# Three graph layers with neighbour means, layer norm, PReLU and a residual

A Trainium2 kernel in raw Bass, and a series of changes to it. Each change is traced through the code, then its result is given.

The kernel runs three layers over units of up to two 128-row tiles, and each engine has its own program that walks the same unit order. TensorE transposes node rows, sums edge messages through comparison matrices and accumulates both products with `start=False` in two alternating `ps_z` buffers, each of which holds one PSUM bank per tile. ScalarE copies the centred bias into `ps_z` ahead of the products, copies the transposes out and squares the results, while VectorE applies norm and PReLU and GpSimd gathers rows by index. Weights and biases are centred beforehand, so the norm needs only the sum of squares. All order between engines, and between dependent VectorE instructions, comes from counted semaphores such as `filled`, `z_ready`, `gained` and `taken`.

## The inputs

The reference program's inputs, by name, type and shape:

~~~text
x: float32 [20000, 512]
src: int32 [5000]
dst: int32 [5000]
L0_gnn_Wl0: float32 [512, 512]
L0_gnn_bl0: float32 [512]
L0_gnn_Wr0: float32 [512, 512]
L0_gnn_g0: float32 [512]
L0_gnn_b0: float32 [512]
L0_gnn_Wl1: float32 [512, 512]
L0_gnn_bl1: float32 [512]
L0_gnn_Wr1: float32 [512, 512]
L0_gnn_g1: float32 [512]
L0_gnn_b1: float32 [512]
L0_gnn_Wl2: float32 [512, 512]
L0_gnn_bl2: float32 [512]
L0_gnn_Wr2: float32 [512, 512]
L0_gnn_g2: float32 [512]
L0_gnn_b2: float32 [512]
L0_gnn_a_prelu: float32 [1]
~~~

## The kernel

This version passes the check below. Parts that the changes do not touch are left out, as marked.

~~~python
from contextlib import ExitStack
import numpy as np
import concourse.bass as bass
from concourse import mybir
P = 128
ALU = mybir.AluOpType
ACT = mybir.ActivationFunctionType
F32 = mybir.dt.float32
F32R = mybir.dt.float32r
BF16 = mybir.dt.bfloat16
I32 = mybir.dt.int32
L = 3
EPS = 1e-5
FAR = 65536.0
APART = 1048576.0
EDGES = P - 1
def reach(eng, sem, count):
    if count > 0:
        eng.wait_ge(sem, count)
def build_program(nc, x, wT, bl, g, b, a_prelu, ident_in, const_in, edge_cols_in, edge_last_in, edge_rows_in,
                  edge_no_in, out):
    N, D = x.shape
    KC = D // P
    ET = edge_cols_in.shape[2]
    EP = ET * P
    NT = -(-(N + ET) // P)
    assert D == 512 and ET % 2 == 0 and NT > ET and N < 2 ** 15
    edge_units = [(t, t + 1) for t in range(0, ET, 2)]
    plain_units = [tuple(range(t, min(t + 2, NT))) for t in range(ET, NT, 2)]
    UL = len(edge_units) + len(plain_units)
    UNITS = L * UL
    LEAD = len(plain_units) - 2 * len(edge_units) + 1
    assert LEAD >= 20
    ORDER = plain_units[:LEAD]
    for i, tiles in enumerate(edge_units):
        ORDER += [tiles, *plain_units[LEAD + 2 * i:min(LEAD + 2 * i + 2, len(plain_units) - 1)]]
    ORDER += plain_units[-1:]
    assert len(ORDER) == UL
    AHEAD = [sum(len(t) for t in ORDER[:i]) for i in range(UL)]
    EDGE_AT = [l * UL + ORDER.index(tiles) for l in range(L) for tiles in edge_units]
    def here(no):
        l, pos = divmod(no, UL)
        return l == 0 or l == L - 1 and pos % 2 == 0
    class Unit:
        def __init__(self, no):
            self.no = no
# ... lines 47 to 53 left out
            self.ahead = NT * self.l + AHEAD[self.pos]
            self.upto = self.ahead + self.n
            self.r2, self.r3 = no % 2, no % 3
            self.here = here(no)
            self.shifts = len([n for n in range(no + 1) if here(n) == self.here])
            self.eno = len(edge_units) * self.l + self.tiles[0] // 2
            self.ring, self.lap = self.pos % OB, self.pos // OB
            self.o_ahead, self.o_upto = self.ahead - NT * (L - 1), self.upto - NT * (L - 1)
    def uses(ring, n, below):
        return len(range(ring, below, n))
    h_dram = [nc.dram_tensor(f"h{l + 1}_scratch", [NT * P, D], F32).ap() for l in range(L - 1)]
    xp_dram = nc.dram_tensor("x_by_slot", [NT * P, D], F32).ap()
    node_dram = nc.dram_tensor("node_of_rank", [EP, 1], I32).ap()
    slot_dram = nc.dram_tensor("slot_of_node", [NT * P, 1], I32).ap()
    rowtab_dram = nc.dram_tensor("edge_row_table", [ET, 2 * P], F32).ap()
    with ExitStack() as ctx:
        def sb(name, shape, dt=F32, where=ctx):
            return where.enter_context(nc.sbuf_tensor(name, shape, dt))
        def sem(name):
            return ctx.enter_context(nc.semaphore(name))
        OB = 6
        wide = [P, KC, D]
        w_sb = [None] * (2 * L)
        for w in range(2, 2 * L):
            w_sb[w] = sb(f"w{w}", wide)
        stage = sb("stage", wide)
        w_neg = sb("w_neg", [P, KC])
        ident = sb("ident", [P, P])
        const = sb("const", [P, const_in.shape[1]])
        gain = sb("gain", [P, L, D])
        shift = sb("shift", [P, L, D])
        bias_rows = sb("bias_rows", [P, L, D])
        nought = sb("nought", [P, D], F32R)
        bias_neg = sb("bias_neg", [P, L])
        ones_full = sb("ones_full", [P, P], F32R)
        slope = sb("slope", [P, 1])
        sign = sb("sign", [P, 1])
        minus_half = sb("minus_half", [P, 4])
        eps = sb("eps", [P, 1])
        hin = [sb(f"hin{i}", [P, 2, D]) for i in range(3)]
        hT = [sb(f"hT{i}", [P, 2, KC, P]) for i in range(2)]
        y = [sb(f"y{i}", [P, 2, D]) for i in range(2)]
        hout = [sb(f"hout{i}", [P, 2, D]) for i in range(3)]
        junk = [sb(f"junk{i}", [P, D]) for i in range(2)]
        ssq = [sb(f"ssq{i}", [P, 4]) for i in range(2)]
        veps = [sb(f"veps{i}", [P, 4]) for i in range(2)]
        rstd = [sb(f"rstd{i}", [P, 4]) for i in range(2)]
        osum = [sb(f"osum{i}", [P, 2]) for i in range(OB)]
        oneg = [sb(f"oneg{i}", [P, 2]) for i in range(OB)]
        omove = [sb(f"omove{i}", [P, 2]) for i in range(OB)]
        msg = [sb(f"msg{i}", [P, D]) for i in range(2)]
        rowtab = sb("rowtab", [P, 2, 2, P])
        same = [sb(f"same{i}", [P, P]) for i in range(2)]
        over = [sb(f"over{i}", [P, P]) for i in range(2)]
        sumT = [sb(f"sumT{i}", [P, KC, P]) for i in range(2)]
        edge_cols = sb("edge_cols", [P, 3, ET], I32)
        node_get = sb("node_get", [P, NT], I32)
        node_put = sb("node_put", [P, NT], I32)
        src_slot = sb("src_slot", [P, ET], I32)
        slot_int = sb("slot_int", [P, ET], I32)
        rank_row = sb("rank_row", [P, ET], I32)
        node_found = sb("node_found", [P, ET], I32)
        dcol = sb("dcol", [P, ET])
        ncol = sb("ncol", [P, ET])
        dlast = sb("dlast", [P, ET])
        is_end = sb("is_end", [P, ET])
# ... lines 120 to 130 left out
        HB = 3
        room = sumT[0][:].rearrange("p k n -> p (k n)").bitcast(BF16)
        HW = NT + 1 + P
# ... lines 134 to 147 left out
        TRI, TILE_ROW, PLACE_ROW = 0, P, P + NT + 1
        EDGE_NO, SLOT_NO, DEAD = 2 * P + NT + 1, 2 * P + NT + 1 + ET, 2 * P + 2 * NT + 1 + ET
# ... lines 150 to 158 left out
        ps_t = ctx.enter_context(nc.psum_tensor("ps_t", [P, 2, D], F32))
        ps_z = [ctx.enter_context(nc.psum_tensor(f"ps_z{i}", [P, 2, D], F32)) for i in range(2)]
        ps_s = [ctx.enter_context(nc.psum_tensor(f"ps_s{i}", [P, D], F32)) for i in range(2)]
# ... lines 162 to 165 left out
        W_SLOT = {1: 3, 2: 24, 3: 32, 4: 40, 5: 48}
        W_DIAG = (2, 4)
        BATCH = 8
        BATCHES = -(-ET // BATCH)
        KNOWN_SLOT = [EDGE_AT[BATCH // 2 * b] - 4 for b in range(BATCHES)]
        EARLY, HALF = 18, 11
        NODE_SLOT = [2 + t if t < EARLY else EDGE_AT[(t - EARLY) // 2] + 1 + t % 2 for t in range(ET)]
        PLACES = EDGE_AT[1:HALF] + [T + i for T in EDGE_AT[HALF:len(edge_units)] for i in range(3)] + [UL, UL + 1, UL + 2]
        PUT_SLOT = PLACES[:ET]
        COUNT_SLOT = 0
        COUNTS_A_SLOT = 3
        TABLE_SLOT = COUNT_SLOT + 1 + -(-ET // COUNTS_A_SLOT)
        SRC_AHEAD = 6
        assert all(NODE_SLOT[t] < KNOWN_SLOT[t // BATCH] < PUT_SLOT[t] for t in range(ET)) and TABLE_SLOT + 3 < LEAD - 1 and PUT_SLOT[0] > TABLE_SLOT + 4
        assert len(PUT_SLOT) == ET and PUT_SLOT[-1] + 2 < EDGE_AT[len(edge_units)] - SRC_AHEAD
        def stats(T):
            last, old = Unit(T - 1), Unit(T - 4)
            if old.exists and old.l < L - 1:
                old = Unit(-1)
            return last, old, slice(0 if last.exists else 2, 4 if old.exists else 2)
        ident_in_sem, const_in_sem = sem("ident_in_sem"), sem("const_in_sem")
        cols_in, rows_in, affine_in, bias_in = sem("cols_in"), sem("rows_in"), sem("affine_in"), sem("bias_in")
        stage_in, w_mean, w_moved, w_diag, w_signed = (
            sem("stage_in"), sem("w_mean"), sem("w_moved"), sem("w_diag"), sem("w_signed"))
        bias_mean, bias_moved, seeded, filled = sem("bias_mean"), sem("bias_moved"), sem("seeded"), sem("filled")
        ready, prep, small, row_step = sem("ready"), sem("prep"), sem("small"), sem("row_step")
        split_out, counted, count_read = sem("split_out"), sem("counted"), sem("count_read")
# ... lines 193 to 201 left out
        squared, veps_done, rstd_done = sem("squared"), sem("veps_done"), sem("rstd_done")
        gained, shifted, shifted_here, h_done, affine_signed = (
            sem("gained"), sem("shifted"), sem("shifted_here"), sem("h_done"), sem("affine_signed"))
        rt_in = sem("rt_in")
        m_in = [sem(f"m_in{j}") for j in range(2)]
# ... lines 207 to 211 left out
        def rows(dram, u):
            return dram[P * u.tiles[0]:P * (u.tiles[0] + u.n), :].rearrange("(j p) d -> p j d", p=P)
        def sync_program(sp):
            def load_weight(w):
                if w == 1:
                    sp.wait_ge(turned, 1)
                if w > 0:
                    sp.wait_ge(w_moved, KC * w)
                sp.dma_start(stage[:], wT[w].rearrange("(c p) k -> p c k", p=P)).then_inc(stage_in, 16)
            def spread(vector, count):
                return vector.rearrange("(a d) -> a d", a=1).to_broadcast([count, vector.shape[0]])
            def store_x(u):
                if u.l > 0:
                    return
                for j in range(u.n):
                    sp.wait_ge(x_in[u.r3][j], 16 * (u.no // 3 + 1))
                sp.dma_start(rows(xp_dram, u), hin[u.r3][:, 0:u.n, :]).then_inc(xp_stored[u.r3], 16)
            def load_h(u):
                if u.l == 0:
                    return
                source = u.no - UL
                sp.wait_ge(turned, u.no - 2)
                sp.wait_ge(h_stored[source % 3], 16 * (source // 3 + 1))
                if u.no - 3 < UL:
                    sp.wait_ge(xp_stored[u.r3], 16 * uses(u.r3, 3, UL))
                sp.dma_start(hin[u.r3][:, 0:u.n, :], rows(h_dram[u.l - 1], u)).then_inc(h_in[u.r3], 16)
            def load_rowtab(u):
                if not u.edge:
                    return
                if u.eno == 0:
                    sp.wait_ge(rowtab_stored, 16)
                reach(sp, e_same, 2 * u.eno)
                t = u.tiles[0]
                pair = rowtab_dram[t:t + 2, :].rearrange("(a t) c -> a (t c)", a=1)
                sp.dma_start(rowtab[:].rearrange("p j c e -> p (j c e)"),
                             pair.to_broadcast([P, 4 * P])).then_inc(rt_in, 16)
            def store_h(u):
                if u.l == L - 1:
                    return
                sp.wait_ge(h_done, u.no + 1)
                sp.dma_start(rows(h_dram[u.l], u), hout[u.r3][:, 0:u.n, :]).then_inc(h_stored[u.r3], 16)
            def load_residual(u):
                if u.l < L - 1:
                    return
                if u.pos == 0:
                    sp.wait_ge(z_ready, NT)
                    for r in range(3):
                        sp.wait_ge(xp_stored[r], 16 * uses(r, 3, UL))
                for j in range(2):
                    reach(sp, o_put[u.ring][j], 16 * u.lap)
                sp.dma_start(o_sb[u.ring][:, 0:u.n, :], rows(xp_dram, u)).then_inc(xr_in[u.ring], 16)
# ... lines 263 to 269 left out
            for l in range(L):
                sp.dma_start(bias_rows[:, l, :], spread(bl[l], P)).then_inc(bias_in, 16)
            sp.dma_start(slope[:], spread(a_prelu, P)).then_inc(affine_in, 16)
            for l in range(L):
# ... lines 274 to 279 left out
            for T in range(-5, UNITS + 3):
                for stage_, ahead in ((store_x, 2), (load_h, 3), (load_residual, -1), (load_rowtab, 5), (store_h, -3)):
                    u = Unit(T + ahead)
                    if u.exists:
                        stage_(u)
# ... lines 285 to 293 left out
        def tensor_program(pe):
            def count_signs(i):
                pe.wait_ge(split_out, i + 1)
                begin, end = i % ET == 0, i % ET == ET - 1
                pe.matmul(signs_a, ones_short[:], tiles_above[i % HB], start=begin, stop=end)
                pe.matmul(signs_b, places_from[i % HB], tiles_above[i % HB], start=begin, stop=end).then_inc(counted, 1)
            def count_tile(i):
                pe.wait_ge(split_out, i + 1)
                above, from_ = tiles_above[i % HB], places_from[i % HB]
                begin, end = i == 0, i == ET - 1
                pe.matmul(count_a, ones_short[:], above[:, 0:NT], start=begin, stop=False)
                pe.matmul(count_a, from_, above[:, 1:NT + 1], start=False, stop=end)
                pe.matmul(count_b, from_, above[:, 0:NT], start=begin, stop=end).then_inc(counted, 1)
            def turn(u):
                if u.l == 0:
                    for j in range(u.n):
                        pe.wait_ge(x_in[u.r3][j], 16 * (u.no // 3 + 1))
                else:
                    pe.wait_ge(h_in[u.r3], 16 * (u.no // 3 + 1 - uses(u.r3, 3, UL)))
                reach(pe, taken, u.no)
                for j in range(u.n):
                    for k in range(KC):
                        mm = pe.transpose(ps_t[:, j, k * P:(k + 1) * P], hin[u.r3][:, j, k * P:(k + 1) * P], ident[:])
                mm.then_inc(turned, 1)
            def sum_messages(u, j):
                if not u.edge:
                    return
                if u.eno == 0:
                    pe.wait_ge(table_done, 3)
                pe.wait_ge(e_same, 2 * u.eno + j + 1)
                pe.wait_ge(m_in[j], 16 * (u.eno + 1))
                reach(pe, e_carry, 2 * u.eno + j - 1)
                for k in range(KC):
                    mm = pe.matmul(ps_s[j][:, k * P:(k + 1) * P], msg[j][:, k * P:(k + 1) * P], same[j][:],
                                   start=True, stop=True)
                mm.then_inc(e_summed, 1)
            def product(acc, a, w, stop):
                for k in range(KC):
                    mm = pe.matmul(acc, a[:, k, :], w_sb[w][:, k, :], start=False, skip_group_check=True,
                                   stop=stop and k == KC - 1)
                return mm
            def product_self(u, j):
                if j >= u.n:
                    return
                if j == 0:
                    pe.wait_ge(taken, u.no + 1)
                    if u.pos == 0:
                        pe.wait_ge(w_moved, KC * (2 * u.l + 1))
                pe.wait_ge(filled, u.ahead + j + 1)
                mm = product(ps_z[u.r2][:, j, :], hT[u.r2][:, j], 2 * u.l, not u.edge)
                if not u.edge:
                    mm.then_inc(z_ready, 1)
            def product_mean(u, j):
                if not u.edge:
                    return
                if u.tiles[0] == 0 and j == 0:
                    pe.wait_ge(w_moved, KC * (2 * u.l + 2))
                pe.wait_ge(e_carry, 2 * u.eno + j + 1)
                product(ps_z[u.r2][:, j, :], sumT[j], 2 * u.l + 1, True).then_inc(z_ready, 1)
            def turn_table(parts):
                for j, (t0, t1) in enumerate(parts):
                    mm = pe.transpose(ps_s[0][0:t1 - t0, j * P:(j + 1) * P], table[:, t0:t1], ident[:])
                mm.then_inc(table_turned, 1)
            pe.wait_ge(ready, 1)
            for acc in ps_z:
                for j in range(2):
                    mm = pe.matmul(acc[:, j, :], ones_full[:], nought[:], start=True, stop=True)
            mm.then_inc(seeded, 1)
            pe.wait_ge(const_in_sem, 16)
            pe.wait_ge(ident_in_sem, 16)
            pe.wait_ge(prep, 3)
            pe.matmul(ends_ahead, tri, is_end[:], start=True, stop=True)
            pe.matmul(ends_in_all, ones_full[:].bitcast(F32), is_end[:], start=True, stop=True).then_inc(small, 1)
            for i in range(ET):
                count_tile(i)
            pe.wait_ge(count_read, 1)
            turn_table([(0, ET)])
            pe.wait_ge(row_step, 4)
            pe.transpose(last_runs, run[:, P - 1:P], ident[0:ET, 0:ET]).then_inc(small, 1)
            pe.wait_ge(row_step, 5)
            pe.transpose(ahead_turned, runs_ahead[0:1, 0:ET], ident[0:1, 0:1]).then_inc(small, 1)
            for T in range(-1, UNITS):
                ahead, u = Unit(T + 1), Unit(T)
                if ahead.exists:
                    turn(ahead)
# ... lines 379 to 397 left out
        def scalar_program(act):
            def center(w, c):
                act.wait_ge(stage_in, 16 * (w + 1))
                if w > 0:
                    act.wait_ge(squared, Unit(W_SLOT[w] + c).ahead)
                reach(act, w_signed, w - 1)
                nc.scalar.activation(junk[0][:], stage[:, c, :], ACT.Identity, scale=-1.0 / D,
                                     accum_out=w_neg[:, c:c + 1]).then_inc(w_mean, 1)
                act.wait_ge(w_mean, KC * w + c + 1)
                nc.scalar.activation(w_sb[w][:, c, :], stage[:, c, :], ACT.Identity,
                                     bias=w_neg[:, c:c + 1]).then_inc(w_moved, 1)
            def center_bias(l):
                rows_, mean = bias_rows[:, l, :], bias_neg[:, l:l + 1]
                nc.scalar.activation(junk[0][:], rows_, ACT.Identity, scale=-1.0 / D, accum_out=mean).then_inc(bias_mean, 1)
                act.wait_ge(bias_mean, l + 1)
                nc.scalar.activation(rows_, rows_, ACT.Identity, bias=mean).then_inc(bias_moved, 1)
            def take(u):
                act.wait_ge(turned, u.no + 1)
                reach(act, z_ready, Unit(u.no - 2).upto if u.no >= 2 else 0)
                nc.scalar.copy(hT[u.r2][:, 0:u.n].rearrange("p j k n -> p (j k n)"),
                               ps_t[:, 0:u.n, :].rearrange("p j d -> p (j d)")).then_inc(taken, 1)
            def square(u, j):
                if j >= u.n:
                    return
                act.wait_ge(z_ready, u.ahead + j + 1)
                reach(act, veps_done, u.no - 1)
                reach(act, squared, Unit(u.no - 1).ahead + j + 1 if u.no > 0 else 0)
                nc.scalar.activation(junk[j][:], ps_z[u.r2][:, j, :], ACT.Square,
                                     accum_out=ssq[u.r2][:, j:j + 1]).then_inc(squared, 1)
            def variance(T):
                last, old, at = stats(T)
                if last.exists:
                    act.wait_ge(squared, last.upto)
                if old.exists:
                    act.wait_ge(o_squared, old.o_upto)
                reach(act, rstd_done, T - 2)
                nc.scalar.activation(veps[(T - 1) % 2][:, at], ssq[(T - 1) % 2][:, at], ACT.Identity, scale=1.0 / D,
                                     bias=eps[:, 0:1]).then_inc(veps_done, 1)
            def fill(u, j):
                if j >= u.n:
                    return
                if u.no >= 2:
                    before = Unit(u.no - 2)
                    act.wait_ge(gained, min(before.ahead + j + 1, before.upto))
                nc.scalar.copy(ps_z[u.r2][:, j, :], bias_rows[:, u.l, :]).then_inc(filled, 1)
            def sign_tile(t):
                i = ET + t
                act.wait_ge(counted, i - HB + 1)
                nc.scalar.activation(tiles_above[i % HB], tile_row, ACT.Sign, bias=key_hi[1][:, t:t + 1])
                nc.scalar.activation(places_from[i % HB], place_row, ACT.Sign,
                                     bias=key_lo[1][:, t:t + 1]).then_inc(split_out, 1)
            def out_square(u, j):
                if u.l < L - 1 or j >= u.n:
                    return
                act.wait_ge(o_mean, u.pos + 1)
                if u.pos == 0:
                    act.wait_ge(w_moved, 2 * L * KC)
                reach(act, veps_done, u.no + 2)
                nc.scalar.activation(stage[:, 2 * u.r2 + j, :], o_sb[u.ring][:, j, :], ACT.Square, bias=oneg[u.ring][:, j:j + 1],
                                     accum_out=ssq[(u.no + 3) % 2][:, 2 + j:3 + j]).then_inc(o_squared, 1)
            def out_norm(u, j):
                if u.l < L - 1 or j >= u.n:
                    return
                act.wait_ge(o_move, u.pos + 1)
                nc.scalar.activation(o_sb[u.ring][:, j, :], o_sb[u.ring][:, j, :], ACT.Identity,
                                     scale=rstd[(u.no + 3) % 2][:, 2 + j:3 + j], bias=omove[u.ring][:, j:j + 1]).then_inc(o_done, 1)
            for c in range(KC):
                center(0, c)
            act.wait_ge(bias_in, 16 * L)
            for l in range(L):
                center_bias(l)
            act.wait_ge(bias_moved, L)
            act.wait_ge(seeded, 1)
            for T in range(-1, UNITS + 4):
                last, ahead, u = Unit(T - 1), Unit(T + 1), Unit(T)
                if last.exists:
                    square(last, 1)
                if 0 < T < UNITS + 4:
                    variance(T)
                if ahead.exists:
                    take(ahead)
                old = Unit(T - 4)
                if old.exists:
                    out_norm(old, 0)
                    out_norm(old, 1)
                if ahead.exists:
                    fill(ahead, 0)
                old = Unit(T - 3)
                if old.exists:
                    out_square(old, 0)
# ... lines 488 to 500 left out
        def gpsimd_program(pool):
            def add_diagonal(w):
                pool.wait_ge(stage_in, 16 * (w + 1))
                pool.wait_ge(ident_in_sem, 16)
                for c in range(KC):
                    diag = stage[:, c, c * P:(c + 1) * P]
                    ins = nc.gpsimd.tensor_tensor(diag, diag, ident[:], ALU.add)
                ins.then_inc(w_diag, 1)
            def gather_x(u):
                if u.l > 0:
                    return
                reach(pool, turned, u.no - 2)
                reach(pool, xp_stored[u.r3], 16 * (u.no // 3))
                if u.edge:
                    pool.wait_ge(nodes_known, 2 + u.tiles[-1] // BATCH)
                for j, t in enumerate(u.tiles):
                    pool.indirect_dma_start(hin[u.r3][:, j, :], None, x,
                                            bass.IndirectOffsetOnAxis(node_get[:, t:t + 1], 0)).then_inc(x_in[u.r3][j], 16)
            def find_source(u):
                if not u.edge or u.l != 1:
                    return
                if u.tiles[0] == 0:
                    pool.wait_ge(slots_put, 16 * ET)
                for t in u.tiles:
                    pool.indirect_dma_start(src_slot[:, t:t + 1], None, slot_dram,
                                            bass.IndirectOffsetOnAxis(edge_cols[:, 2, t:t + 1], 0)).then_inc(src_found, 16)
            def gather_messages(u):
# ... lines 528 to 535 left out
                for j, t in enumerate(u.tiles):
                    index = edge_cols[:, 2, t:t + 1] if u.l == 0 else src_slot[:, t:t + 1]
                    pool.indirect_dma_start(msg[j][:], None, x if u.l == 0 else h_dram[u.l - 1],
                                            bass.IndirectOffsetOnAxis(index, 0)).then_inc(m_in[j], 16)
            def root(T):
                last, old, at = stats(T)
                pool.wait_ge(veps_done, T)
                before, old_before, _ = stats(T - 2)
                if before.exists:
                    pool.wait_ge(gained, before.upto)
                if old_before.exists:
                    pool.wait_ge(o_done, old_before.o_upto)
# ... lines 548 to 553 left out
            def add_shift(u):
                if u.here:
                    return
                if u.shifts == 1:
                    pool.wait_ge(affine_signed, 1)
                pool.wait_ge(gained, u.upto)
                moved = shift[:, u.l:u.l + 1, :].to_broadcast([P, u.n, D])
                nc.gpsimd.tensor_tensor(y[u.r2][:, 0:u.n, :], y[u.r2][:, 0:u.n, :], moved, ALU.add).then_inc(shifted, 1)
            def put_out(u):
                if u.l < L - 1:
                    return
                for j, t in enumerate(u.tiles):
                    pool.wait_ge(o_done, u.o_ahead + j + 1)
                    pool.indirect_dma_start(out, bass.IndirectOffsetOnAxis(node_put[:, t:t + 1], 0),
                                            o_sb[u.ring][:, j, :], None,
                                            bounds_check=N - 1, oob_is_err=False).then_inc(o_put[u.ring][j], 16)
            pool.wait_ge(nodes_known, 1)
            pool.wait_ge(cols_in, 16)
            for T in range(-3, UNITS + 6):
                last = Unit(T - 1)
                if 0 < T < UNITS + 4:
                    root(T)
                old = Unit(T - 5)
                if old.exists:
                    put_out(old)
                for stage_, ahead in ((gather_x, 3), (gather_messages, 3), (find_source, SRC_AHEAD)):
                    u = Unit(T + ahead)
                    if u.exists:
                        stage_(u)
                for t in range(ET):
# ... lines 584 to 588 left out
                    if T == PUT_SLOT[t]:
# ... lines 590 to 593 left out
                        pool.indirect_dma_start(slot_dram, bass.IndirectOffsetOnAxis(node_put[:, t:t + 1], 0),
                                                slot_int[:, t:t + 1], None,
                                                bounds_check=N - 1, oob_is_err=False).then_inc(slots_put, 16)
                for w in W_DIAG:
                    if T == W_SLOT[w] - 2:
# ... lines 599 to 604 left out
        def vector_program(dve):
            steps = [0, 0]
            def then(ins):
                steps[0] += 1
                ins.then_inc(prep, 1)
                dve.wait_ge(prep, steps[0])
            def then_row(ins):
                steps[1] += 1
                ins.then_inc(row_step, 1)
                dve.wait_ge(row_step, steps[1])
            def split_tile(i):
                reach(dve, counted, i - HB + 1)
                nc.vector.tensor_scalar(tiles_above[i % HB], tile_row, key_hi[0][:, i:i + 1], None, ALU.is_gt)
                nc.vector.tensor_scalar(places_from[i % HB], place_row, key_lo[0][:, i:i + 1], None,
                                        ALU.is_ge).then_inc(split_out, 1)
            def split_key(which):
                then(nc.vector.tensor_copy(key_int[which][:], key[which][:]))
                then(nc.vector.tensor_scalar(key_part[:], key_int[which][:], 7, None, ALU.arith_shift_right))
                then(nc.vector.tensor_copy(key_hi[which][:], key_part[:]))
                then(nc.vector.tensor_scalar(key_part[:], key_int[which][:], P - 1, None, ALU.bitwise_and))
                then(nc.vector.tensor_copy(key_lo[which][:], key_part[:]))
            def find_edge_nodes(b):
                at = slice(BATCH * b, min(BATCH * (b + 1), ET))
                dve.wait_ge(nodes_found[b], 16 * len(range(ET)[at]))
                then(nc.vector.tensor_copy(offs[:, at], node_found[:, at]))
                then(nc.vector.tensor_tensor(fcol[:, at], dcol[:, at], offs[:, at], ALU.subtract))
                then(nc.vector.tensor_tensor(fcol[:, at], fcol[:, at], is_end[:, at], ALU.mult))
                then(nc.vector.tensor_tensor(offs[:, at], offs[:, at], fcol[:, at], ALU.add))
                then(nc.vector.tensor_scalar(node_get[:, at], offs[:, at], 0.0, float(N - 1), ALU.max, ALU.min))
                nc.vector.tensor_tensor(node_put[:, at], offs[:, at], dead_far[:, at], ALU.add).then_inc(nodes_known, 1)
            def normal(u):
                dve.wait_ge(rstd_done, u.no + 1)
                reach(dve, h_done, u.no - 1)
                if u.no == 0:
                    dve.wait_ge(rowtab_stored, 16)
                    dve.wait_ge(affine_signed, 2)
                for j in range(u.n):
                    nc.vector.scalar_tensor_tensor(y[u.r2][:, j, :], ps_z[u.r2][:, j, :], rstd[u.r2][:, j:j + 1],
                                                   gain[:, u.l, :], ALU.mult, ALU.mult).then_inc(gained, 1)
            def sign_affine():
                then(nc.vector.tensor_scalar(sign[:], slope[:], 1.0, -2.0, ALU.is_gt, ALU.mult))
                then(nc.vector.tensor_scalar(sign[:], sign[:], 1.0, None, ALU.add))
                nc.vector.tensor_scalar(shift[:], shift[:], sign[:, 0:1], None, ALU.mult).then_inc(affine_signed, 1)
                nc.vector.tensor_scalar(gain[:], gain[:], sign[:, 0:1], None, ALU.mult).then_inc(affine_signed, 1)
            def sign_weight(w):
                if w in W_DIAG:
                    dve.wait_ge(w_diag, W_DIAG.index(w) + 1)
                dve.wait_ge(stage_in, 16 * (w + 1))
                nc.vector.tensor_scalar(stage[:], stage[:], sign[:, 0:1], None, ALU.mult).then_inc(w_signed, 1)
            def add_shift_here(u):
                if not u.here:
                    return
                dve.wait_ge(gained, u.upto)
                moved = shift[:, u.l:u.l + 1, :].to_broadcast([P, u.n, D])
                nc.vector.tensor_tensor(y[u.r2][:, 0:u.n, :], y[u.r2][:, 0:u.n, :], moved, ALU.add).then_inc(shifted_here, 1)
            def prelu(u):
                dve.wait_ge(shifted_here if u.here else shifted, u.shifts)
                if u.no - 3 < UL * (L - 1):
                    reach(dve, h_stored[u.r3], 16 * (u.no // 3))
                nc.vector.scalar_tensor_tensor(hout[u.r3][:, 0:u.n, :], y[u.r2][:, 0:u.n, :], slope[:, 0:1],
                                               y[u.r2][:, 0:u.n, :], ALU.mult, ALU.max).then_inc(h_done, 1)
            def compare(u):
                if not u.edge:
                    return
                dve.wait_ge(rt_in, 16 * (u.eno + 1))
                reach(dve, e_summed, 2 * u.eno)
                for j, t in enumerate(u.tiles):
                    nc.vector.scalar_tensor_tensor(over[j][:], rowtab[:, j, 0, :], dlast[:, t:t + 1], rowtab[:, j, 1, :],
                                                   ALU.is_equal, ALU.mult)
                    nc.vector.scalar_tensor_tensor(same[j][:], rowtab[:, j, 0, :], dcol[:, t:t + 1], rowtab[:, j, 1, :],
                                                   ALU.is_equal, ALU.mult).then_inc(e_same, 1)
            def carry(u, j):
# ... lines 677 to 679 left out
                if u.eno > 0:
                    before = Unit(EDGE_AT[u.eno - 1])
                    dve.wait_ge(z_ready, before.ahead + j + 1)
                if u.tiles[j] == 0:
                    nc.vector.tensor_copy(sumT[j][:].rearrange("p k n -> p (k n)"), ps_s[j][:]).then_inc(e_carry, 1)
                    return
                if u.eno == 0:
                    dve.wait_ge(slot_stored, 32)
                dve.wait_ge(e_carry, 2 * u.eno + j)
                dve.wait_ge(e_same, 2 * u.eno + 2)
                for k in range(KC):
                    ins = nc.vector.scalar_tensor_tensor(sumT[j][:, k, :], over[j][:], sumT[1 - j][:, k, P - 1:P],
                                                         ps_s[j][:, k * P:(k + 1) * P], ALU.mult, ALU.add)
                ins.then_inc(e_carry, 1)
            def out_sum(u):
                if u.l < L - 1:
                    return
                dve.wait_ge(xr_in[u.ring], 16 * (u.lap + 1))
                dve.wait_ge(h_done, u.no + 1)
                for j in range(u.n):
                    nc.vector.scalar_tensor_tensor(o_sb[u.ring][:, j, :], hout[u.r3][:, j, :], sign[:, 0:1], o_sb[u.ring][:, j, :],
                                                   ALU.mult, ALU.add, accum_out=osum[u.ring][:, j:j + 1]).then_inc(o_summed, 1)
            def out_mean(u):
                if u.l < L - 1:
                    return
                dve.wait_ge(o_summed, u.o_upto)
                nc.vector.tensor_scalar(oneg[u.ring][:, 0:u.n], osum[u.ring][:, 0:u.n], -1.0 / D, None,
                                        ALU.mult).then_inc(o_mean, 1)
            for sums in ssq:
                nc.vector.memset(sums[:], 1.0)
            for sums in osum:
                nc.vector.memset(sums[:], 0.0)
            nc.vector.memset(ones_short[:], 1.0)
            nc.vector.memset(zeros[:], 0.0)
            nc.vector.memset(runs_ahead[:, 0:1], 0.0)
            nc.vector.memset(minus_half[:], -0.5)
            nc.vector.memset(eps[:], EPS)
            nc.vector.memset(nought[:].bitcast(F32), 0.0)
            nc.vector.memset(ones_full[:].bitcast(F32), 1.0).then_inc(ready, 1)
            dve.wait_ge(cols_in, 16)
            then(nc.vector.tensor_copy(dcol[:], edge_cols[:, 0, :]))
            then(nc.vector.tensor_copy(ncol[:], edge_cols[:, 1, :]))
            then(nc.vector.tensor_tensor(is_end[:], dcol[:], ncol[:], ALU.not_equal))
            dve.wait_ge(const_in_sem, 16)
            then(nc.vector.tensor_scalar(apart[:], is_end[:], -APART, APART, ALU.mult, ALU.add))
            then(nc.vector.tensor_copy(tile_row, const[:, TILE_ROW:TILE_ROW + NT + 1]))
            then(nc.vector.tensor_copy(place_row, const[:, PLACE_ROW:PLACE_ROW + P]))
            dve.wait_ge(ready, 1)
            dve.wait_ge(small, 1)
            then(nc.vector.tensor_tensor_scan(offs[:], ends_in_all, zeros[:], 0.0, ALU.add, ALU.add))
            then(nc.vector.tensor_scalar(total[:], offs[:, ET - 1:ET], float(ET), None, ALU.add))
            then(nc.vector.tensor_tensor(rank[:], offs[:], ends_in_all, ALU.subtract))
            then(nc.vector.tensor_tensor(rank[:], rank[:], ends_ahead, ALU.add))
            then(nc.vector.tensor_tensor(fcol[:], dcol[:], rank[:], ALU.subtract))
            then(nc.vector.scalar_tensor_tensor(key[0][:], fcol[:], total[:, 0:1], apart[:], ALU.add, ALU.add))
            split_key(0)
            for i in range(ET):
                split_tile(i)
            then(nc.vector.tensor_scalar(table[:], slot_no, total[:, 0:1], None, ALU.subtract))
            dve.wait_ge(counted, ET)
            then(nc.vector.tensor_tensor(table[:], table[:], count_a, ALU.add))
            steps[0] += 1
            nc.vector.tensor_tensor(table[:], table[:], count_b, ALU.subtract).then_inc(prep, 1)
            dve.wait_ge(prep, steps[0])
            then(nc.vector.tensor_copy(node_put[:, ET:NT], table[:, ET:NT]))
            nc.vector.tensor_scalar(node_get[:, ET:NT], table[:, ET:NT], float(N - 1), None, ALU.min).then_inc(nodes_known, 1)
            nc.vector.tensor_copy(slot_int[:], slot_no[:, 0:ET]).then_inc(count_read, 1)
            then(nc.vector.tensor_tensor(fcol[:], edge_no_col, rank[:], ALU.subtract))
            then(nc.vector.tensor_scalar(fcol[:], fcol[:], total[:, 0:1], float(EP - 1), ALU.add, ALU.min))
            then(nc.vector.tensor_copy(rank_row[:], fcol[:]))
            dve.wait_ge(table_turned, 1)
            nc.vector.tensor_copy(table_int[0:ET, 0, :], ps_s[0][0:ET, 0:P]).then_inc(table_done, 1)
            then(nc.vector.tensor_tensor(key[1][:], dcol[:], apart[:], ALU.add))
            split_key(1)
            then(nc.vector.tensor_scalar(key_hi[1][:], key_hi[1][:], -1.0, -0.5, ALU.mult, ALU.add))
            nc.vector.tensor_scalar(key_lo[1][:], key_lo[1][:], -1.0, 0.5, ALU.mult, ALU.add).then_inc(keys_known, 1)
            dve.wait_ge(rows_in, 16 * 3)
            then_row(nc.vector.tensor_copy(rowf, edge_rows))
            then_row(nc.vector.tensor_tensor(first, rowf[:, 0, :], rowf[:, 1, :], ALU.not_equal))
            then_row(nc.vector.tensor_tensor(first, first, edge_no, ALU.mult))
            then_row(nc.vector.tensor_tensor_scan(run, first, first, 0.0, ALU.max, ALU.max))
# ... lines 761 to 774 left out
            for T in range(-1, UNITS + 3):
                last, ahead, u = Unit(T - 1), Unit(T + 1), Unit(T)
                old = Unit(T - 3)
                if old.exists:
                    prelu(old)
# ... lines 780 to 784 left out
                if last.exists:
                    normal(last)
                    add_shift_here(last)
                if Unit(T + 3).exists:
                    compare(Unit(T + 3))
                for w, at in W_SLOT.items():
                    if T == at - 1 and w > 1:
# ... lines 792 to 815 left out
def kernel(**inputs):
    import concourse.bacc as bacc
    from concourse.bass_utils import run_bass_kernel_spmd
    nc = bacc.Bacc("TRN2", target_bir_lowering=False, num_devices=1)
    arrays = {}
    def given(name, array):
        array = np.ascontiguousarray(array)
        arrays[f"in_{name}"] = array
        return nc.dram_tensor(f"in_{name}", array.shape, mybir.dt.from_np(array.dtype), kind="ExternalInput").ap()
    x_in, src_in, dst_in = inputs["x"], np.asarray(inputs["src"]), np.asarray(inputs["dst"])
    N, E = x_in.shape[0], src_in.shape[0]
    ET = -(-E // EDGES)
    ET += ET % 2
    NT = -(-(N + ET) // P)
    per_layer = lambda name: [given(f"{name}{l}", inputs[f"L0_gnn_{name}{l}"]) for l in range(L)]
    def tiled(vector, fill, end):
        full = np.full(ET * EDGES, fill, vector.dtype)
        full[:E] = vector
        full = full.reshape(ET, EDGES)
        return np.concatenate([full, full[:, -1:] if end is None else np.full((ET, 1), end, vector.dtype)], 1)
    after = np.append(dst_in[1:], np.int32(-5)).astype(np.int32)
    ahead = np.append(np.int32(-6), dst_in[:-1]).astype(np.int32)
# ... lines 838 to 845 left out
    same_row = lambda row: np.tile(np.asarray(row, np.float32), (P, 1))
# ... lines 847 to 856 left out
    out = nc.dram_tensor("out", x.shape, F32, kind="ExternalOutput").ap()
# ... lines 858 to 863 left out
~~~

## The check

Each version is built for the chip and then run in the instruction-level simulator with its race detector on. The run must end, and the outputs must be finite and agree with the reference within bounds. A version can fail by a data race (a PSUM bank conflict among them), a semaphore race, a deadlock, NaN or inf, wrong values, a read of memory that it has not written, or a refusal by the build. The simulator fills memory that was never written with NaN and refuses most reads of bytes that still belong to an earlier tile.

## Change 1, to the kernel above

~~~diff
--- before.py
+++ after.py
@@ -84,6 +84,7 @@
         shift = sb("shift", [P, L, D])
         bias_rows = sb("bias_rows", [P, L, D])
         nought = sb("nought", [P, D], F32R)
+        first_row = sb("first_row", [P, P])
         bias_neg = sb("bias_neg", [P, L])
         ones_full = sb("ones_full", [P, P], F32R)
         slope = sb("slope", [P, 1])
@@ -339,7 +340,12 @@
                     pe.wait_ge(taken, u.no + 1)
                     if u.pos == 0:
                         pe.wait_ge(w_moved, KC * (2 * u.l + 1))
-                pe.wait_ge(filled, u.ahead + j + 1)
+                if u.l < L - 1:
+                    pe.wait_ge(filled, u.ahead + j + 1)
+                else:
+                    before = Unit(u.no - 2)
+                    pe.wait_ge(gained, min(before.ahead + j + 1, before.upto))
+                    pe.matmul(ps_z[u.r2][:, j, :], first_row[:], bias_rows[:, u.l, :], start=True, stop=False)
                 mm = product(ps_z[u.r2][:, j, :], hT[u.r2][:, j], 2 * u.l, not u.edge)
                 if not u.edge:
                     mm.then_inc(z_ready, 1)
@@ -434,7 +440,7 @@
                 nc.scalar.activation(veps[(T - 1) % 2][:, at], ssq[(T - 1) % 2][:, at], ACT.Identity, scale=1.0 / D,
                                      bias=eps[:, 0:1]).then_inc(veps_done, 1)
             def fill(u, j):
-                if j >= u.n:
+                if j >= u.n or u.l == L - 1:
                     return
                 if u.no >= 2:
                     before = Unit(u.no - 2)
@@ -715,6 +721,8 @@
             nc.vector.memset(minus_half[:], -0.5)
             nc.vector.memset(eps[:], EPS)
             nc.vector.memset(nought[:].bitcast(F32), 0.0)
+            nc.vector.memset(first_row[:], 0.0)
+            nc.vector.memset(first_row[0:1, :], 1.0)
             nc.vector.memset(ones_full[:].bitcast(F32), 1.0).then_inc(ready, 1)
             dve.wait_ge(cols_in, 16)
             then(nc.vector.tensor_copy(dcol[:], edge_cols[:, 0, :]))
~~~

The last layer's bias now enters `ps_z` through a `start=True, stop=False` matmul of `first_row` with `bias_rows` instead of `fill`, and two adjacent memsets build `first_row`. Two things are to be checked: whether the memset of `first_row[0:1, :]` is ordered after the memset of all of `first_row`, and whether the wait on `gained` orders that matmul after every earlier reader of its `ps_z` bank.

In `vector_program`, `nc.vector.memset(first_row[:], 0.0)` writes all 128 partitions, and the next instruction, `nc.vector.memset(first_row[0:1, :], 1.0)`, writes partition 0 again over the same 128 columns. Neither carries a `then_inc`, and no wait stands between them. The first wait of this engine, `dve.wait_ge(cols_in, 16)`, comes after both, and `ready` is raised only by the memset of `ones_full` that follows. The Trainium skill, "VectorE: DVE Perf Modes", calls the drain between two vector operations a start-to-start gap and not a data-visibility fence. Nothing orders the second write of partition 0 after the first.

The earlier readers of a `ps_z` bank are `normal` and `square` of the unit two before. `normal` adds one to `gained` per tile, so `min(before.ahead + j + 1, before.upto)` follows its read. For `square`, ScalarE's `variance` waits for `squared` to reach `before.upto` ahead of `take(u)`, and `product_self` waits for `taken`. Against those earlier readers that bank is safe.

The race detector therefore meets two unordered writes of `first_row`.

Verdict: it fails with a data race.

Result: the version failed with a data race.

~~~text
RaceCondition: Single-core race (core 0)
WRITE(first_row) without proper synchronization with prior op WRITE(first_row) which is DVE instruction #15, but this WRITE is only synchronized with DVE instructions through #0.
Prior Instruction I-16774 : DVE Memset out=[dt.float32@first_row_set:[[128, 128], [1, 128]]] mode=Const constant=0 
Current Instruction I-16775 : DVE Memset out=[dt.float32@first_row_set:[[128, 1], [1, 128]]] mode=Const constant=1065353216 
~~~

## Change 2, to the kernel above

~~~diff
--- before.py
+++ after.py
@@ -84,6 +84,7 @@
         shift = sb("shift", [P, L, D])
         bias_rows = sb("bias_rows", [P, L, D])
         nought = sb("nought", [P, D], F32R)
+        first_row = sb("first_row", [P, P])
         bias_neg = sb("bias_neg", [P, L])
         ones_full = sb("ones_full", [P, P], F32R)
         slope = sb("slope", [P, 1])
@@ -339,7 +340,12 @@
                     pe.wait_ge(taken, u.no + 1)
                     if u.pos == 0:
                         pe.wait_ge(w_moved, KC * (2 * u.l + 1))
-                pe.wait_ge(filled, u.ahead + j + 1)
+                if u.l < L - 1:
+                    pe.wait_ge(filled, u.ahead + j + 1)
+                else:
+                    before = Unit(u.no - 2)
+                    pe.wait_ge(gained, min(before.ahead + j + 1, before.upto))
+                    pe.matmul(ps_z[u.r2][:, j, :], first_row[:], bias_rows[:, u.l, :], start=True, stop=True)
                 mm = product(ps_z[u.r2][:, j, :], hT[u.r2][:, j], 2 * u.l, not u.edge)
                 if not u.edge:
                     mm.then_inc(z_ready, 1)
@@ -434,7 +440,7 @@
                 nc.scalar.activation(veps[(T - 1) % 2][:, at], ssq[(T - 1) % 2][:, at], ACT.Identity, scale=1.0 / D,
                                      bias=eps[:, 0:1]).then_inc(veps_done, 1)
             def fill(u, j):
-                if j >= u.n:
+                if j >= u.n or u.l == L - 1:
                     return
                 if u.no >= 2:
                     before = Unit(u.no - 2)
@@ -715,6 +721,7 @@
             nc.vector.memset(minus_half[:], -0.5)
             nc.vector.memset(eps[:], EPS)
             nc.vector.memset(nought[:].bitcast(F32), 0.0)
+            nc.vector.memset(first_row[:], 0.0)
             nc.vector.memset(ones_full[:].bitcast(F32), 1.0).then_inc(ready, 1)
             dve.wait_ge(cols_in, 16)
             then(nc.vector.tensor_copy(dcol[:], edge_cols[:, 0, :]))
@@ -725,6 +732,7 @@
             then(nc.vector.tensor_copy(tile_row, const[:, TILE_ROW:TILE_ROW + NT + 1]))
             then(nc.vector.tensor_copy(place_row, const[:, PLACE_ROW:PLACE_ROW + P]))
             dve.wait_ge(ready, 1)
+            nc.vector.memset(first_row[0:1, :], 1.0)
             dve.wait_ge(small, 1)
             then(nc.vector.tensor_tensor_scan(offs[:], ends_in_all, zeros[:], 0.0, ALU.add, ALU.add))
             then(nc.vector.tensor_scalar(total[:], offs[:, ET - 1:ET], float(ET), None, ALU.add))
~~~

The last layer's bias now enters `ps_z` through a `start=True, stop=True` matmul of `first_row` with `bias_rows` instead of `fill`, with `first_row`'s two memsets on either side of the wait on `ready`. Two things are to be checked: whether the tensor engine's waits order its reads of `first_row` after both memsets, and whether `product` adds to the bias in `ps_z` after that `stop=True`.

The memset of all of `first_row` stands before the memset of `ones_full` that raises `ready`, and the vector engine waits for `ready` before it sets partition 0 to one, so a semaphore orders the two writes. The tensor engine waits for `ready`, and in `count_tile(0)` for `split_out` to reach 1. That increment sits on `split_tile(0)`, behind the second memset. The Trainium skill, "PSUM — Partial Sum Buffer", states that VectorE's queue is strict FIFO and that increments attached to an engine instruction fire on its completion. Both memsets precede the read.

One row of ones and 127 of zeros make every output row equal `bias_rows` of partition 0, which `spread` put in all partitions; `bias_moved` is awaited before any `take`, and `taken` before the matmul. The output is 512 fp32 values, one 2 KiB bank, so `start=True` leaves the other `j` alone and sets every bit it writes. The same page says `last_mm` has no effect on these bits, so `product`, with `start=False`, adds to the bias.

`gained` covers the old read by `normal`, and `taken`, issued behind `variance`, the read by `square`.

Verdict: it passes the check.

Result: the version passed the check.

## Change 3, on top of change 2

~~~diff
--- before.py
+++ after.py
@@ -721,7 +721,6 @@
             nc.vector.memset(minus_half[:], -0.5)
             nc.vector.memset(eps[:], EPS)
             nc.vector.memset(nought[:].bitcast(F32), 0.0)
-            nc.vector.memset(first_row[:], 0.0)
             nc.vector.memset(ones_full[:].bitcast(F32), 1.0).then_inc(ready, 1)
             dve.wait_ge(cols_in, 16)
             then(nc.vector.tensor_copy(dcol[:], edge_cols[:, 0, :]))
~~~

The change removes the memset of all of `first_row` to zero, and keeps the later memset of its partition 0 to one. Two things are to be checked: whether the tensor engine's waits order its read of `first_row` after the remaining memset, and whether every partition of `first_row` that the bias matmul contracts over holds a written, finite value.

The remaining `nc.vector.memset(first_row[0:1, :], 1.0)` stands behind `dve.wait_ge(ready, 1)` and before `split_tile(0)` in the vector queue. The tensor engine waits in `count_tile(0)` for `split_out` to reach 1, an increment of that later instruction, and the vector queue is strict FIFO. The write of partition 0 is therefore finished long before the last layer's first unit, and this order holds.

The matmul takes `first_row[:]` as its stationary operand, all 128 partitions by 128 columns, and contracts over the 128 partitions with `bias_rows[:, u.l, :]`. The allocation writes nothing, and the memset fills one partition. The other 127 × 128 values are never written. In the simulator they are NaN and the instruction reads them at the first tile of the last layer, where the read of unwritten memory is met.

A chip would be harmed as well. `spread` put the bias in every partition of `bias_rows`, so whatever bytes lie in partitions 1 to 127 of `first_row` would weight 127 further copies of it into `ps_z`.

Verdict: it reads memory that it has not written, or goes out of bounds.

Result: the version read memory that it had not written, or went out of bounds.

~~~text
RuntimeError: Attempt to read data for sbuf tensor first_row (id: 18) accessed memory that's partially uninitialized
~~~
